# Rescheduling the layer-norm-2 gap scaling and row normalisation inside the vector engine's token step

A Trainium2 kernel in raw Bass, reviewed for correctness before it was run.

## The reference

~~~python
import numpy as np
import jax
import jax.numpy as jnp
def _softmax(x, axis=-1):
    return jax.nn.softmax(x, axis=axis)
def _gelu(x):
    return jax.nn.gelu(x, approximate=True)
def _silu(x):
    return jax.nn.silu(x)
def _sigmoid(x):
    return jax.nn.sigmoid(x)
def _layernorm(x, axis=-1, eps=1e-05):
    m = jnp.mean(x, axis=axis, keepdims=True)
    v = jnp.var(x, axis=axis, keepdims=True)
    return (x - m) / jnp.sqrt(v + eps)
def _scatter_add(tgt, idx, src, axis=0):
    return tgt.at[idx].add(src)
def _segment_sum(src, seg, n):
    return jax.ops.segment_sum(src, seg, n)
kernel_name = 'mk_vit_tower_d1_tok_img512_r4_ed41d7'
def setup_inputs(seed: int=0):
    np.random.seed(seed)
    _w = jnp.asarray
    def _rec_inputs():
        import jax
        import jax.numpy as jnp
        _rk = jax.random.key(seed)
        x = -0.000190493 + 0.999948 * jax.random.normal(jax.random.fold_in(_rk, 1), (64, 2, 104, 104), jnp.float32)
        return x
    x = _rec_inputs()
    def _L0_tok_setup():
        import jax, jax.numpy as jnp
        import numpy as np
        HP = 4
        PATCH = 8
        EPS = 1e-07
        def _shifts(x):
            h, w = (x.shape[2], x.shape[3])
            pad2 = ((0, 0), (0, 0))
            left_up = jnp.pad(x[:, :, HP:, :w - HP], pad2 + ((0, HP), (HP, 0)))
            right_up = jnp.pad(x[:, :, HP:, HP:], pad2 + ((0, HP), (0, HP)))
            left_down = jnp.pad(x[:, :, :h - HP, :w - HP], pad2 + ((HP, 0), (HP, 0)))
            right_down = jnp.pad(x[:, :, :h - HP, HP:], pad2 + ((HP, 0), (0, HP)))
            return (left_up, right_up, left_down, right_down)
        key = jax.random.key(seed)
        k1, k2, k3, k4 = jax.random.split(key, 4)
        B, C, S = (128, 2, 104)
        embed_dim = 128
        x = jax.random.normal(k1, (B, C, S, S), dtype=jnp.float32)
        gamma = 1.0 + 0.05 * jax.random.normal(k2, (10, S, S), dtype=jnp.float32)
        beta = 0.05 * jax.random.normal(k3, (10, S, S), dtype=jnp.float32)
        W = 0.02 * jax.random.normal(k4, (embed_dim, 10, PATCH, PATCH), dtype=jnp.float32)
        b = jnp.zeros((embed_dim,), dtype=jnp.float32)
        return {'x': x, 'gamma': gamma, 'beta': beta, 'W': W, 'b': b}
    _L0_tok_all = _L0_tok_setup()
    _L0_tok_in = {k: v for k, v in _L0_tok_all.items() if k in ('gamma', 'beta', 'W', 'b')}
    del _L0_tok_all
    def _L0_attn_setup():
        import jax, jax.numpy as jnp
        import numpy as np
        HEADS = 8
        DIM_HEAD = 64
        NB_FEATURES = 64
        DIM = 128
        key = jax.random.key(seed)
        ks = jax.random.split(key, 4)
        b, n = (2, 2048)
        x = jax.random.normal(ks[0], (b, n, DIM), jnp.float32)
        Wqkv = jax.random.normal(ks[1], (3 * HEADS * DIM_HEAD, DIM), jnp.float32) / np.sqrt(DIM).astype(np.float32)
        Wout = jax.random.normal(ks[2], (DIM, HEADS * DIM_HEAD), jnp.float32) / np.sqrt(HEADS * DIM_HEAD).astype(np.float32)
        bout = jnp.zeros((DIM,), jnp.float32)
        proj = jax.random.normal(ks[3], (NB_FEATURES, DIM_HEAD), jnp.float32) / np.sqrt(DIM_HEAD).astype(np.float32)
        return {'x': x, 'Wqkv': Wqkv, 'Wout': Wout, 'bout': bout, 'proj': proj}
    _L0_attn_all = _L0_attn_setup()
    _L0_attn_in = {k: v for k, v in _L0_attn_all.items() if k in ('Wqkv', 'Wout', 'bout', 'proj')}
    del _L0_attn_all
    def _L0_ffn_setup():
        import jax, jax.numpy as jnp
        import numpy as np
        B, S, D, F, E, K = (4, 512, 128, 512, 8, 2)
        key = jax.random.key(seed)
        kx, kg, kw, kv, k2 = jax.random.split(key, 5)
        scale = 0.02
        return {'x': jax.random.normal(kx, (B, S, D), dtype=jnp.float32), 'Wg': jax.random.normal(kg, (D, E), dtype=jnp.float32) * scale, 'W': jax.random.normal(kw, (E, D, F), dtype=jnp.float32) * scale, 'V': jax.random.normal(kv, (E, D, F), dtype=jnp.float32) * scale, 'W2': jax.random.normal(k2, (E, F, D), dtype=jnp.float32) * scale}
    _L0_ffn_all = _L0_ffn_setup()
    _L0_ffn_in = {k: v for k, v in _L0_ffn_all.items() if k in ('Wg', 'W', 'V', 'W2')}
    del _L0_ffn_all
    return {'x': x, 'L0_tok_gamma': _L0_tok_in['gamma'], 'L0_tok_beta': _L0_tok_in['beta'], 'L0_tok_W': _L0_tok_in['W'], 'L0_tok_b': _L0_tok_in['b'], 'L0_attn_Wqkv': _L0_attn_in['Wqkv'], 'L0_attn_Wout': _L0_attn_in['Wout'], 'L0_attn_bout': _L0_attn_in['bout'], 'L0_attn_proj': _L0_attn_in['proj'], 'L0_ffn_Wg': _L0_ffn_in['Wg'], 'L0_ffn_W': _L0_ffn_in['W'], 'L0_ffn_V': _L0_ffn_in['V'], 'L0_ffn_W2': _L0_ffn_in['W2']}
def reference(x, L0_tok_gamma, L0_tok_beta, L0_tok_W, L0_tok_b, L0_attn_Wqkv, L0_attn_Wout, L0_attn_bout, L0_attn_proj, L0_ffn_Wg, L0_ffn_W, L0_ffn_V, L0_ffn_W2):
    import jax
    import jax.numpy as jnp
    def _L0_tok_ref(x, gamma, beta, W, b):
        import jax, jax.numpy as jnp
        import numpy as np
        HP = 4
        PATCH = 8
        EPS = 1e-07
        def _shifts(x):
            h, w = (x.shape[2], x.shape[3])
            pad2 = ((0, 0), (0, 0))
            left_up = jnp.pad(x[:, :, HP:, :w - HP], pad2 + ((0, HP), (HP, 0)))
            right_up = jnp.pad(x[:, :, HP:, HP:], pad2 + ((0, HP), (0, HP)))
            left_down = jnp.pad(x[:, :, :h - HP, :w - HP], pad2 + ((HP, 0), (HP, 0)))
            right_down = jnp.pad(x[:, :, :h - HP, HP:], pad2 + ((HP, 0), (0, HP)))
            return (left_up, right_up, left_down, right_down)
        lu, ru, ld, rd = _shifts(x)
        concat = jnp.concatenate((x, lu, ru, ld, rd), axis=1)
        mean = jnp.mean(concat, axis=(1, 2, 3), keepdims=True)
        var = jnp.var(concat, axis=(1, 2, 3), keepdims=True)
        normed = (concat - mean) * jax.lax.rsqrt(var + EPS)
        normed = normed * gamma[None] + beta[None]
        y = jax.lax.conv_general_dilated(normed, W, window_strides=(PATCH, PATCH), padding='VALID', dimension_numbers=('NCHW', 'OIHW', 'NCHW'))
        y = y + b[None, :, None, None]
        B, E = (y.shape[0], y.shape[1])
        y = y.reshape(B, E, -1).transpose(0, 2, 1)
        return y
    def _L0_attn_ref(x, Wqkv, Wout, bout, proj):
        import jax, jax.numpy as jnp
        import numpy as np
        HEADS = 8
        DIM_HEAD = 64
        NB_FEATURES = 64
        DIM = 128
        b, n, _ = x.shape
        scale = DIM_HEAD ** (-0.5)
        qkv = jnp.einsum('bnd,ed->bne', x, Wqkv)
        q, k, v = jnp.split(qkv, 3, axis=-1)
        to_heads = lambda t: t.reshape(b, n, HEADS, DIM_HEAD).transpose(0, 2, 1, 3)
        q = to_heads(q) * scale
        k = to_heads(k)
        v = to_heads(v)
        q_prime = jnp.exp(jnp.einsum('bhnd,fd->bhnf', q, proj))
        k_prime = jnp.exp(jnp.einsum('bhnd,fd->bhnf', k, proj))
        k_sum = k_prime.sum(axis=2)
        D = jnp.einsum('bhnf,bhf->bhn', q_prime, k_sum)
        D_inv = 1.0 / (D + 1e-06)
        context = jnp.einsum('bhmf,bhmd->bhfd', k_prime, v)
        out = jnp.einsum('bhnf,bhfd->bhnd', q_prime, context) * D_inv[..., None]
        out = out.transpose(0, 2, 1, 3).reshape(b, n, HEADS * DIM_HEAD)
        return jnp.einsum('bne,de->bnd', out, Wout) + bout
    def _L0_ffn_ref(x, Wg, W, V, W2):
        import jax, jax.numpy as jnp
        import numpy as np
        B, S, D, F, E, K = (4, 512, 128, 512, 8, 2)
        gate_logits = jnp.einsum('bsd,de->bse', x, Wg)
        topv, topi = jax.lax.top_k(gate_logits, K)
        w = jax.nn.softmax(topv, axis=-1)
        gw = jnp.sum(w[..., None] * jax.nn.one_hot(topi, E, dtype=x.dtype), axis=-2)
        y = jnp.zeros_like(x)
        n_experts = W.shape[0]
        for e in range(n_experts):
            h = jax.nn.silu(jnp.einsum('bsd,df->bsf', x, W[e])) * jnp.einsum('bsd,df->bsf', x, V[e])
            y = y + gw[..., e:e + 1] * jnp.einsum('bsf,fd->bsd', h, W2[e])
        return y
    h = _L0_tok_ref(x, L0_tok_gamma, L0_tok_beta, L0_tok_W, L0_tok_b)
    h = h + _L0_attn_ref(_layernorm(h, axis=-1), L0_attn_Wqkv, L0_attn_Wout, L0_attn_bout, L0_attn_proj)
    h = h + _L0_ffn_ref(_layernorm(h, axis=-1), L0_ffn_Wg, L0_ffn_W, L0_ffn_V, L0_ffn_W2)
    return h
_drawn_inputs = setup_inputs
def setup_inputs(seed=0):
    import zlib
    import numpy as np
    out = dict(_drawn_inputs(seed))
    spreads = {'L0_tok_b': (0.0, 0.1), 'L0_attn_bout': (0.0, 0.1)}
    factors = {'L0_ffn_Wg': 4.482, 'L0_ffn_W': 3.89, 'L0_ffn_V': 3.853, 'L0_ffn_W2': 3.857}
    for name, (base, spread) in spreads.items():
        noise = np.random.default_rng([zlib.crc32(name.encode()), seed]).standard_normal(out[name].shape)
        drawn = base * np.exp(spread * noise) if base else spread * noise
        out[name] = jnp.asarray(drawn.astype(out[name].dtype))
    for name, factor in factors.items():
        out[name] = (out[name] * factor).astype(out[name].dtype)
    return out
~~~

## The kernel before

This version passed the check below.

Parts that the change does not touch are left out, as marked.

~~~python
from contextlib import ExitStack
import numpy as np
import concourse.bass as bass
from concourse import mybir
F32 = mybir.dt.float32
F32R = mybir.dt.float32r
U32 = mybir.dt.uint32
I32 = mybir.dt.int32
ALU = mybir.AluOpType
ACT = mybir.ActivationFunctionType
AX_X = mybir.AxisListType.X
B, C, S = 64, 2, 104
PATCH, HALF = 8, 4
NP1 = S // PATCH
NP2 = NP1 + 1
TOK = NP1 * NP1
D = 128
HEADS, DH, NF = 8, 64, 64
F, E = 512, 8
NTOK = B * TOK
GI = 8
NG = B // GI
R0, R1 = GI * NP1, GI * NP2
NPAIR = B // 2
PT = 2 * TOK
NCH, HEAD = 3, 128
TAIL = TOK - HEAD
COLS, ROWS = divmod(HEAD, NP1)
PLACES = [run for i in range(2) for run in (
    (i, 0, i, 0, COLS, 0, NP1), (i, COLS * NP1, i, COLS, 1, 0, ROWS),
    (2, 64 * i, i, COLS, 1, ROWS, NP1 - ROWS), (2, 64 * i + NP1 - ROWS, i, COLS + 1, NP1 - COLS - 1, 0, NP1))]
QW = 2 * HEAD + 64 + TAIL + 1
NTRASH = 4 * 128
SUMS = 32
PART = TOK // 2 + 2
FIRST = [0, TOK // 2]
NSTAT = 5 * C * S * S
TT = 256
CAP = NTOK + TT
TILES_E = -(-NTOK // TT)
NT = (2 * NTOK) // TT + E
RW = D + 2
QS = DH ** -0.5
_SEGS = dict(ident=128, sel44=R1, sel0=R1, wab=2, e127=HEADS * HEADS, iota8=8, iotacap=8,
# ... lines 45 to 50 left out
NCONST = _o
NKEPT = SEG["selr"][0]
# ... lines 53 to 86 left out
def at_least(eng, sem, value):
    if not (isinstance(value, int) and value <= 0):
        eng.wait_ge(sem, value)
def wait_alone(eng, met, *waits):
# ... lines 91 to 94 left out
def build(nc, x, gamma, beta, convw, convb, wqkv, wout, bout, proj, wg, ffw, ffv, ffw2, const, out):
    with ExitStack() as ctx:
        cst = ctx.enter_context(nc.sbuf_tensor("cst", [128, NKEPT], F32))
        counts = ctx.enter_context(nc.sbuf_tensor("counts", [128, E], F32))
        table = ctx.enter_context(nc.sbuf_tensor("table", [1, NT, 3], I32))
        wv_all = ctx.enter_context(nc.sbuf_tensor("wv_all", [128, E, 2, F], F32))
        sorted_rows = nc.dram_tensor("sorted_rows", [E * CAP + TT + NTRASH, RW], F32, kind="Internal").ap()
        bank = [ctx.enter_context(nc.psum_tensor(f"bank{i}", [128, 512], F32)) for i in range(8)]
        tokens(nc, x, gamma, beta, convw, convb, wqkv, wout, bout, proj, wg, ffw, ffv, ffw2, const, out, cst, counts, table,
               wv_all, sorted_rows, bank)
def tokens(nc, x, gamma, beta, convw, convb, wqkv, wout, bout, proj, wg, ffw, ffv, ffw2, const, out, cst, counts, table,
               wv_all, sorted_rows, bank):
    with ExitStack() as ctx:
        def sb(name, shape, dt=F32):
            return ctx.enter_context(nc.sbuf_tensor(name, shape, dt))
        def sem(name):
            return ctx.enter_context(nc.semaphore(name))
# ... lines 112 to 176 left out
        with ExitStack() as images:
            def sb_image(name, shape):
                return images.enter_context(nc.sbuf_tensor(name, shape, F32))
# ... lines 180 to 197 left out
        HALVES = [(0, 7), (7, NP1)]
        S_ = {}
# ... lines 200 to 227 left out
        def steps(eng, step):
            def group(g, first=False, fr=True, par=0):
                for k in range(4):
                    step(4 * g + k, k, g, par, True, not (first and k < 1), not (first and k < 2),
                         not (first and k < 3), fr)
            group(0, first=True)
            for g in range(1, NG - 1):
# ... lines 235 to 242 left out
        PIECES = [[(1, 0, 4)], [(0, 0, 4)], [(1, 4, 4)], [(1, 12, 2), (0, 12, 1)], [(0, 4, 4)], [(0, 8, 4)], [(1, 8, 4)]]
        NPIECE = len(PIECES)
        TURN = {1: [None, None, 0, 1], 2: [None, None, 2, 3], 3: [4, 5, 6, None]}
# ... lines 246 to 262 left out
        def _(sp):
# ... lines 264 to 285 left out
            def step(n, k, g, par, a, b, c, d, fr):
                if n == 0:
                    load_group(1)
                if k == 2 and g + 2 < NG:
                    load_group(g + 2)
                if n == 2:
# ... lines 292 to 315 left out
            for q in range(2):
                sp.wait_ge(s(f"scattered{q}"), NPAIR // 2 * 96)
            sp.wait_ge(s("table_ready"), 2)
            expert_sync(sp, "rows", 0)
        @block.tensor
        def _(pe):
# ... lines 322 to 327 left out
            def front_piece(G, f, at_bank=0, ahead=0):
# ... lines 329 to 339 left out
                t.then_inc(s("front_t"), 1)
            def turn_maps(o_, t, half):
                for px in range(*HALVES[half]):
                    at = 5 * NP1 * (px - HALVES[half][0])
                    q = pe.transpose(o_[:, at:at + 5 * NP1], patched[t][:, px], ident[0:5 * NP1, 0:5 * NP1])
                return q
            pe.wait_ge(s("const_in"), 16)
            pe.wait_ge(s("gamma_patched"), 1)
            for half in range(2):
                turn_maps(bank[5 + half], 0, half).then_inc(s("gamma_mm"), 1)
            image_stats(0)
            pe.wait_ge(s("wc_in"), 16)
# ... lines 352 to 396 left out
            def step(n, k, g, par, a, b, c, d, fr):
                mb, mc, md = n - 1, n - 2, n - 3
                pb, pc, pd = (k + 1) % 2, k % 2, (k + 1) % 2
                def front(i):
                    if fr and k in TURN and TURN[k][i] is not None:
                        front_piece(g + 1, TURN[k][i])
                def broadcast(j):
# ... lines 404 to 463 left out
                for j in range(NCH):
                    if b:
# ... lines 466 to 469 left out
                        k_tokens(j)
                    if c and j < 2:
                        pe.wait_ge(s("qn_done"), 4 * mc + j + 1)
                        broadcast(j + 2)
# ... lines 474 to 482 left out
                for i in range(2):
                    if c:
# ... lines 485 to 488 left out
                        if i == 1:
                            t.then_inc(s("out_done"), 1)
                    if d and i == 1:
                        pe.wait_ge(s("before_step"), NCH * (md + 1))
                        if a:
# ... lines 494 to 521 left out
                front(3)
                if fr and k == 0:
                    image_stats(g + 1)
                if b:
# ... lines 526 to 556 left out
        def _(ve):
# ... lines 558 to 577 left out
                ve.wait_ge(s("colsum_ready"), 4 * (G + 1))
                sums = colsum[:].rearrange("p (s e) -> p e s", e=2)
                ve.tensor_scalar(part[:, 2:4], sums[:, 0], K("wab")[0:R1, 0:1], None, ALU.mult).then_inc(s("part_a"), 1)
                ve.wait_ge(s("part_a"), G + 1)
                at_least(ve, s("imgstat_done"), G)
                ve.scalar_tensor_tensor(out=part[:, 0:2], in0=sums[:, 1], scalar=K("wab")[0:R1, 1:2], in1=part[:, 2:4],
                                        op0=ALU.mult, op1=ALU.add).then_inc(s("part_ready"), 1)
            def image_var(G):
                ve.wait_ge(s("imgstat_done"), G + 1)
                ve.tensor_copy(imgstat[:], image_sum[:, :].rearrange("p (l s) -> p l s", l=2)).then_inc(s("imgstat_read"), 1)
                ve.wait_ge(s("imgstat_read"), G + 1)
                ve.tensor_tensor(imgtmp[:], imgstat[:, :, 0], imgstat[:, :, 0], ALU.mult).then_inc(s("mean_squared"), 1)
                ve.wait_ge(s("mean_squared"), G + 1)
                ve.tensor_tensor(imgvar[:], imgstat[:, :, 1], imgtmp[:], ALU.subtract).then_inc(s("imgvar_ready"), 1)
            def image_shift(G):
                ve.wait_ge(s("imgrstd_ready"), G + 1)
                ve.scalar_tensor_tensor(out=imgshift[:], in0=imgstat[:, :, 0], scalar=-1.0, in1=imgrstd[:],
                                        op0=ALU.mult, op1=ALU.mult).then_inc(s("imgshift_ready"), 1)
                ve.wait_ge(s("imgshift_ready"), G + 1)
                for at, lo in ((0, 0), (NP2 - 1, HALF)):
                    ve.tensor_copy(nrm44[:, at].rearrange("p (k i) -> p k i", i=PATCH)[:, :, lo:lo + HALF],
                                   imgshift[:, 0:1].unsqueeze(2).to_broadcast([R1, C * PATCH, HALF])).then_inc(s("pads_normal"), 1)
            ve.wait_ge(s("const_in"), 16)
            image_parts(0)
            for half, (lo, hi) in enumerate(HALVES):
                ve.wait_ge(s("gamma_mm"), half + 1)
                ve.tensor_copy(gam[:, :, lo:hi].rearrange("p g x y -> p x g y"),
                               bank[5 + half][:, 0:5 * NP1 * (hi - lo)].rearrange("p (x g y) -> p x g y", x=hi - lo, g=5)
                               ).then_inc(s("gam_copied"), 1)
            image_var(0)
            ve.wait_ge(s("wc_mm"), 1)
            ve.tensor_copy(wct[:, 0:4].rearrange("p g k -> p (g k)"), bank[1][:, :]).then_inc(s("wc_copied"), 1)
            image_shift(0)
            ve.wait_ge(s("wc_mm"), 2)
            ve.tensor_copy(wct[:, 4], bank[2][:, 0:128]).then_inc(s("wc_copied"), 1)
            ve.wait_ge(s("pj_mm"), 1)
            for h in range(2):
                ve.tensor_copy(pjT[64 * h:64 * h + 64, 64 * h:64 * h + 64], bank[4][64 * h:64 * h + 64, 0:64]).then_inc(s("pj_copied"), 1)
            ve.wait_ge(s("wo_mm"), 1)
            for h in range(2):
                ve.tensor_copy(woT[64 * h:64 * h + 64, :, h], bank[3][64 * h:64 * h + 64, :].rearrange("p (j n) -> p j n", j=4)
                               ).then_inc(s("wo_copied"), 1)
            def front_piece(G, f, par, at_bank=0):
                ve.wait_ge(s("front_t"), NPIECE * G + f + 1)
                at = 0
                for kind, px0, w in PIECES[f]:
                    n_ = (NP1, NP2)[kind]
                    src = bank[at_bank][:, at:at + GI * n_ * w].rearrange("p (x b y) -> p x b y", x=w, b=GI)
                    at += GI * n_ * w
                    for q, dy, dx in ([(0, 0, 0)] if kind == 0 else [(1, 1, 0), (2, 1, 1), (3, 0, 0), (4, 0, 1)]):
                        lo, hi = max(px0 - dx, 0), min(px0 + w - dx, NP1)
                        if lo >= hi:
                            continue
                        i0 = lo + dx - px0
                        dst = patches[:, par, q].rearrange("p b (x y) -> p x b y", y=NP1)
                        t = ve.tensor_tensor(dst[:, lo:hi], src[:, i0:i0 + hi - lo, :, dy:dy + NP1],
                                             gam[:, q, lo:hi].unsqueeze(2).to_broadcast([128, hi - lo, GI, NP1]), ALU.mult)
                t.then_inc(s("front_evac"), 1)
            def norm_stats(src, which, m, stat, agg):
                for ch in range(NCH):
                    ve.bn_stats(bns[:, which, ch], src(ch)).then_inc(stat, 1)
                wait_alone(ve, setup_met, (stat, NCH * m + NCH))
                for ch in range(NCH):
                    ve.bn_aggr(mv[:, which, ch], bns[:, which, ch]).then_inc(agg, 1)
            for f in range(NPIECE):
                front_piece(0, f, 0, (0, 7)[f % 2])
                if f == 0:
                    ve.wait_ge(s("qkv_in"), 16)
                    for j in range(4):
                        t = ve.tensor_scalar(wv_c[:, j], qkv_raw[:, 2, j], qkv_raw[:, 2, j, D - 1:D], None, ALU.subtract)
                    t.then_inc(s("wv_centred"), 1)
            for t, scale in ((0, QS), (1, 1.0)):
                ve.wait_ge(s("qk_high"), t + 1)
                hi, lo = ((wqp, wkp)[t][:, a_] for a_ in range(2))
                ve.scalar_tensor_tensor(out=lo, in0=bank[4 + t][:, :], scalar=scale, in1=hi.bitcast(F32),
                                        op0=ALU.mult, op1=ALU.subtract).then_inc(s("qk_low"), 1)
            ve.wait_ge(s("cbeta_mm"), 1)
            ve.wait_ge(s("bias_in"), 32)
            ve.tensor_scalar(cbeta[:], bank[2][:, 0:TOK], convb_sb[:, 0:1], None, ALU.add).then_inc(s("cbeta_ready"), 1)
            ve.tensor_copy(ident_gate[:, 0:D], ident)
            for which, square in enumerate((ones, tri)):
                ve.tensor_copy(whole_numbers[:, which], square).then_inc(s("rank_squares"), 1)
            ve.wait_ge(s("gate_mean"), 1)
            ve.scalar_tensor_tensor(out=ident_gate[:, D:], in0=bank[2][:, 256:256 + E], scalar=-1.0 / D, in1=wg_sb[:],
                                    op0=ALU.mult, op1=ALU.add).then_inc(s("gate_centred"), 1)
            ve.wait_ge(s("sel_in"), 16)
            ve.tensor_copy(pick_head[:], selr[0:104].rearrange("p (i j f) -> p i j f", i=2, j=4)).then_inc(s("pick_copied"), 1)
            ve.tensor_copy(wvo[:, :, D:], K("e127").rearrange("p (h g) -> p h g", h=HEADS)).then_inc(s("wvo_ready"), 1)
            ve.wait_ge(s("cbeta_ready"), 1)
            def step(n, k, g, par, a, b, c, d, fr):
                mb, mc, md = n - 1, n - 2, n - 3
                pb, pc, pd = (k + 1) % 2, k % 2, (k + 1) % 2
                half = lambda off: 2 * g + (k + off) // 2
                def front(i):
                    if fr and k in TURN and TURN[k][i] is not None:
                        if TURN[k][i] == 0:
                            at_least(ve, s("conv_done"), 4 * g)
                        front_piece(g + 1, TURN[k][i], 1 - par)
                def normalise(j):
                    ve.wait_ge(s("bc_done"), 4 * mc + j + 1)
                    q = qf[:, pc, j].rearrange("p (i t) -> p i t", i=2)
                    ve.tensor_tensor(q, q, bank[(7, 1)[j % 2]][:, 0:PT + 2].rearrange("p (i t) -> p i t", i=2)[:, :, 0:TOK],
                                     ALU.mult).then_inc(s("qn_done"), 1)
                if not a:
                    lo_low(ve, n - NPAIR, 0)
                if d:
                    ve.wait_ge(s("ln2_rstd"), md + 1)
                    at_least(ve, s(f"scattered{pd}"), 96 * half(-3))
                    ve.tensor_tensor(gaps[:], gap[:], rstd[:, 1], ALU.mult).then_inc(s("gap_ready"), 1)
                def normal_rows():
                    for ch in range(NCH):
                        t = ve.tensor_scalar(xrow[:, pd, 0, ch, 0:D], h2[:, pd, ch], mv[:, 1, ch, 0:1],
                                             rstd[:, 1, ch:ch + 1], ALU.subtract, ALU.mult)
                    t.then_inc(s("ln2_x"), 1)
                if d and not a:
                    normal_rows()
                if c:
                    ve.wait_ge(s("d8_done"), mc + 1)
                    ve.tensor_scalar(dsum[:], bank[7][:, 0:PART], 1e-6, None, ALU.add).then_inc(s("dsum_ready"), 1)
                    ve.wait_ge(s("dsum_ready"), mc + 1)
                    ve.reciprocal(rden[:], dsum[:]).then_inc(s("rden_whole"), 1)
                    ve.wait_ge(s("rden_whole"), mc + 1)
                    def high(u):
                        return rparts[64 * u:64 * u + 64, FIRST[u]:(FIRST[1], TOK + 1)[u]]
                    def whole(u):
                        return rden[64 * u:64 * u + 64, 0:(FIRST[1], PART)[u]]
                    for u in range(2):
                        t = ve.tensor_copy(high(u), whole(u))
                    t.then_inc(s("rden_high"), 1)
                    ve.wait_ge(s("rden_high"), mc + 1)
                    for u in range(2):
                        t = ve.tensor_tensor(rparts[64 - 64 * u:128 - 64 * u, FIRST[u]:(FIRST[1], TOK + 1)[u]], whole(u),
                                             high(u).bitcast(F32), ALU.subtract)
                    t.then_inc(s("rden_ready"), 1)
                if a:
                    ve.wait_ge(s("conv_done"), n + 1)
                    at_least(ve, s("h2t_done"), n - 3)
                    for part, tok in ((heads, slice(0, HEAD)), (tails, slice(HEAD, TOK))):
                        t = ve.tensor_tensor(part(h1T[:, k]), by_image(bank[1][:, 0:PT])[:, :, tok],
                                             cbeta[:, tok].unsqueeze(1).to_broadcast([128, 2, tok.stop - tok.start]), ALU.add)
                    t.then_inc(s("h1_ready"), 1)
                if fr and k == 1:
                    image_shift(g + 1)
                if c:
                    normalise(0)
                if a:
                    ve.wait_ge(s("h1t_done"), n + 1)
                    norm_stats(lambda ch: bank[2][:, D * ch:D * ch + D], 0, n, s("ln1_bn"), s("ln1_mv"))
                if c:
                    normalise(1)
                if not a:
                    lo_low(ve, n - NPAIR, 1)
                front(0)
                if c:
                    normalise(2)
                if a:
                    ve.wait_ge(s("ln1_rstd"), n + 1)
                    at_least(ve, s("g_done"), 2 * (n - 1))
                    for ch in range(NCH):
                        t = ve.tensor_scalar(xtok[:, pc, ch], bank[2][:, D * ch:D * ch + D], mv[:, 0, ch, 0:1],
                                             rstd[:, 0, ch:ch + 1], ALU.subtract, ALU.mult)
                    t.then_inc(s("ln1_x"), 1)
                if c:
                    normalise(3)
                if d and a:
                    normal_rows()
                if d:
                    choose(md)
                front(1)
                if a:
                    ve.wait_ge(s("xt_done"), n + 1)
                    ve.memset(xtok[:, pc, :, D - 1:D], 1.0).then_inc(s("x_ones"), 1)
                    ve.wait_ge(s("xT_high"), n + 1)
                    ve.tensor_tensor(xT[:, pc, 1], bank[3][:, 0:NCH * 128], xT[:, pc, 0].bitcast(F32), ALU.subtract
                                     ).then_inc(s("xT_low"), 1)
                if not a:
                    lo_low(ve, n - NPAIR, 2)
                if d:
                    place(md, pd, 96 * half(-3))
                if c:
                    ve.wait_ge(s("out_done"), mc + 1)
                    for part, tok in ((heads, slice(0, HEAD)), (tails, slice(HEAD, TOK))):
                        t = ve.scalar_tensor_tensor(out=part(h1T[:, (k + 2) % 4]), in0=by_image(bank[7][:, 0:PT])[:, :, tok],
                                                    scalar=bout_sb[:, 0:1], in1=part(h1T[:, (k + 2) % 4]), op0=ALU.add, op1=ALU.add)
                    t.then_inc(s("attn_added"), 1)
                if fr and k == 0:
                    image_parts(g + 1)
                front(2)
                if c:
                    ve.wait_ge(s("h2_copied"), mc + 1)
                    norm_stats(lambda ch: h2[:, pc, ch], 1, mc, s("ln2_bn"), s("ln2_mv"))
                    best(mc)
                front(3)
                if fr and k == 0:
                    image_var(g + 1)
            def best(m):
                ve.tensor_copy(logit[:], h2_rows[:, :, D:]).then_inc(s("logit_read"), 1)
                wait_alone(ve, setup_met, (s("logit_read"), m + 1))
                for ch in range(NCH):
                    ve.max(top[:, ch], logit[:, ch]).then_inc(s("top_ready"), 1)
                ve.wait_ge(s("top_ready"), NCH * m + NCH)
                ve.tensor_tensor(gap[:], top[:, :, 1], top[:, :, 0], ALU.subtract).then_inc(s("gap_whole"), 1)
                ve.wait_ge(s("gap_whole"), m + 1)
            def choose(m):
                for ch in range(NCH):
                    t = ve.max_index(topi[:, ch], top[:, ch], logit[:, ch])
                t.then_inc(s("topi_ready"), 1)
                ve.wait_ge(s("topi_ready"), m + 1)
                ve.tensor_tensor(topf[:], topi[:, :, 0:2], K("dup").rearrange("p (c j) -> p c j", c=NCH), ALU.add
                                 ).then_inc(s("topf_ready"), 1)
                ve.wait_ge(s("topf_ready"), m + 1)
                for j in range(2):
                    t = ve.tensor_tensor(pick[:, j], K("iota8").unsqueeze(1).to_broadcast([128, NCH, E]),
                                         topf[:, :, j:j + 1].to_broadcast([128, NCH, E]), ALU.is_equal)
                t.then_inc(s("pick_ready"), 1)
                ve.wait_ge(s("pick_ready"), m + 1)
                ve.tensor_tensor(both[:], pick[:, 0], pick[:, 1], ALU.add).then_inc(s("both_ready"), 1)
                ve.wait_ge(s("both_ready"), m + 1)
                for ch in range(NCH):
                    ve.tensor_tensor(before[:, ch + 1], before[:, ch].bitcast(F32), both[:, ch].bitcast(F32), ALU.add
                                     ).then_inc(s("before_step"), 1)
                    if ch < NCH - 1:
                        ve.wait_ge(s("before_step"), NCH * m + ch + 1)
                ve.wait_ge(s("before_step"), NCH * m + NCH)
            def place(m, p, scattered):
                ve.wait_ge(s("egap_ready"), m + 1)
                ve.tensor_scalar(esum[:], egap[:], 1.0, None, ALU.add).then_inc(s("esum_ready"), 1)
                ve.wait_ge(s("esum_ready"), m + 1)
                ve.reciprocal(xrow[:, p, 0, :, D], esum[:]).then_inc(s("w0_ready"), 1)
                ve.wait_ge(s("w0_ready"), m + 1)
                ve.tensor_tensor(xrow[:, p, 1, :, D], egap[:], xrow[:, p, 0, :, D], ALU.mult).then_inc(s("w1_ready"), 1)
                ve.wait_ge(s("rank_done"), m + 1)
                rank = ranks[:, :].rearrange("p (c e) -> p c e", c=NCH + 1)
                ve.tensor_tensor(slots[:], rank[:, 0:NCH], K("iotacap").unsqueeze(1).to_broadcast([128, NCH, E]), ALU.add
                                 ).then_inc(s("slots_ready"), 1)
                ve.tensor_copy(counts[:], rank[:, NCH]).then_inc(s("counts_ready"), 1)
                ve.tensor_copy(before[:, 0], before[:, NCH].bitcast(F32)).then_inc(s("rank_read"), 1)
                ve.wait_ge(s("slots_ready"), m + 1)
                ve.tensor_tensor(pslot[:], slots[:].unsqueeze(1).to_broadcast([128, 2, NCH, E]), pick[:], ALU.mult).then_inc(s("pslot_ready"), 1)
                ve.wait_ge(s("pslot_ready"), m + 1)
                ve.tensor_reduce(slotf[:], pslot[:], AX_X, ALU.add).then_inc(s("slotf_ready"), 1)
                ve.wait_ge(s("slotf_ready"), m + 1)
                at_least(ve, s(f"scattered{p}"), scattered)
                ve.tensor_tensor(sloti[:, p], slotf[:], K("junk").rearrange("p (q j c) -> p q j c", q=2, j=2)[:, p], ALU.add
                                 ).then_inc(s("sloti_ready"), 1)
            steps(ve, step)
            link = [0]
            def chain(q):
                link[0] += 1
                q.then_inc(s("table_step"), 1)
                ve.wait_ge(s("table_step"), link[0])
            ve.wait_ge(s("counts_ready"), NPAIR)
            chain(ve.tensor_tensor(endf[:], counts[0:1], K("iotacap")[0:1], ALU.add))
            ve.tensor_copy(ends[:], endf[:]).then_inc(s("ends_ready"), 1)
            chain(ve.tensor_tensor(has[:], counts[0:1].unsqueeze(2).to_broadcast([1, E, TILES_E]),
                                   K("steps")[0:1].unsqueeze(1).to_broadcast([1, E, TILES_E]), ALU.is_gt))
            chain(ve.tensor_reduce(tiles[:], has[:], AX_X, ALU.add))
            chain(ve.tensor_tensor(upto[:], tiles[:].unsqueeze(1).to_broadcast([1, E, E]),
                                   K("incl")[0:1].rearrange("p (a b) -> p a b", a=E), ALU.mult))
            chain(ve.tensor_reduce(cum[:], upto[:], AX_X, ALU.add))
            chain(ve.tensor_tensor(past[:], K("tile")[0:1].unsqueeze(2).to_broadcast([1, NT, E]),
                                   cum[:].unsqueeze(1).to_broadcast([1, NT, E]), ALU.is_ge))
            chain(ve.tensor_tensor(pastn[:], past[:], tiles[:].unsqueeze(1).to_broadcast([1, NT, E]), ALU.mult))
            chain(ve.tensor_reduce(owner[:], past[:], AX_X, ALU.add))
            chain(ve.tensor_reduce(first_tile[:], pastn[:], AX_X, ALU.add))
            chain(ve.tensor_tensor(inner[:], K("tile")[0:1], first_tile[:], ALU.subtract))
            chain(ve.tensor_scalar(base[:], owner[:], float(CAP), None, ALU.mult))
            chain(ve.scalar_tensor_tensor(out=row[:], in0=inner[:], scalar=float(TT), in1=base[:], op0=ALU.mult, op1=ALU.add))
            ve.tensor_scalar(table[:, :, 0], row[:], float(E * CAP), None, ALU.min).then_inc(s("table_ready"), 1)
            ve.tensor_scalar(table[:, :, 1], owner[:], float(E - 1), None, ALU.min).then_inc(s("table_ready"), 1)
            chain(ve.tensor_scalar(full[:], owner[:], float(E), 32.0, ALU.is_lt, ALU.mult))
            chain(ve.tensor_tensor(alike[:, 1:], owner[:, 1:], owner[:, 0:NT - 1], ALU.is_equal))
            chain(ve.tensor_tensor(inner[:, 1:], alike[:, 1:], full[:, 1:], ALU.mult))
            ve.tensor_copy(table[:, 0:1, 2], K("lag")[0:1, 0:1])
            ve.tensor_tensor(table[:, 1:, 2], K("lag")[0:1, 1:], inner[:, 1:], ALU.subtract).then_inc(s("table_ready"), 1)
            expert_vector(ve)
        @block.scalar
        def _(ac):
            def copy_edges(G):
                ac.wait_ge(s("raw_in"), 16 * NRAW * (G + 1))
                rows = raw44[:].rearrange("p c k x -> p (c k) x")
                for e_, lo in ((0, 0), (1, S - HALF)):
                    ac.activation(edges[:, :, e_], rows[:, :, lo:lo + HALF], ACT.Copy).then_inc(s("edges_ready"), 1)
            def image_sums(G):
                at_least(ac, s("front_t"), NPIECE * G)
                at_least(ac, s("norm_done"), 3 * G)
                at_least(ac, s("part_ready"), G)
                copy_edges(G)
                ac.activation(nrm44[:, 0:NP1].rearrange("p x n -> p (x n)"), raw44[:].rearrange("p c k x -> p (c k x)"), ACT.Copy,
                              accum_out=colsum[:, 0:1]).then_inc(s("colsum_ready"), 1)
                ac.wait_ge(s("edges_ready"), 2 * (G + 1))
                ac.activation(edge_out[:], edges[:], ACT.Copy, accum_out=colsum[:, 1:2]).then_inc(s("colsum_ready"), 1)
            def image_squares(G, summed=2):
                ac.wait_ge(s("edges_ready"), 2 * (G + 1))
# ... lines 872 to 901 left out
            ac.copy(patched[1].rearrange("p x (k i) -> p k x i", i=PATCH),
                    braw.rearrange("p c k (x i) -> p (c k) x i", i=PATCH)).then_inc(s("beta_patched"), 1)
            for half, (lo, hi) in enumerate(HALVES):
                ac.wait_ge(s("beta_mm"), half + 1)
                ac.copy(bT[:, :, lo:hi].rearrange("p g x y -> p x g y"),
                        bank[6][:, 0:5 * NP1 * (hi - lo)].rearrange("p (x g y) -> p x g y", x=hi - lo, g=5)
                        ).then_inc(s("beta_copied"), 1)
                ac.wait_ge(s("qk_mm"), half + 1)
                ac.mul((wqp, wkp)[half][:, 0], bank[4 + half][:, :], (QS, 1.0)[half]).then_inc(s("qk_high"), 1)
            for jj in range(2):
                ac.wait_ge(s("vo_mm"), jj + 1)
                ac.copy(wvo[:, 4 * jj:4 * jj + 4, 0:D], bank[(3, 1)[jj]][:, :].rearrange("p (h n) -> p h n", h=4)
                        ).then_inc(s("vo_copied"), 1)
            def step(n, k, g, par, a, b, c, d, fr):
                mb, mc, md = n - 1, n - 2, n - 3
                pb, pc, pd = (k + 1) % 2, k % 2, (k + 1) % 2
                def m_copy(f):
                    i, jj = f // 2, f % 2
# ... lines 920 to 936 left out
                if b:
                    at_least(ac, s("g_done"), 2 * mb)
                    for ch in range(NCH):
                        ac.wait_ge(s("k_mm"), NCH * mb + ch + 1)
                        ac.activation(kf[:, ch], bank[4 + ch % 2][:, :], ACT.Exp).then_inc(s("k_exp"), 1)
                if fr and k == 1:
                    image_norm(g + 1, 1)
                if not a:
                    lo_high(ac, n - NPAIR, 1)
                if d:
                    ac.wait_ge(s("gap_ready"), md + 1)
                    at_least(ac, s("w1_ready"), md)
                    ac.activation(egap[:], gaps[:], ACT.Exp).then_inc(s("egap_ready"), 1)
                if fr and k == 0:
                    image_sums(g + 1)
                if a:
                    ac.wait_ge(s("xt_done"), n + 1)
                    at_least(ac, s("k_mm"), NCH * (n - 1))
                    ac.copy(xT[:, pc, 0], bank[3][:, 0:NCH * 128]).then_inc(s("xT_high"), 1)
                if fr and k == 0:
                    image_squares(g + 1)
                if fr and k == 1:
                    image_norm(g + 1, 0)
                if not a:
# ... lines 961 to 980 left out
        def _(po):
            def root(dst, src, tmp, eps, half, v_done, r_done, turn):
                po.tensor_scalar(tmp, src, eps, 1.0, ALU.add, ALU.mult).then_inc(v_done, 1)
                po.wait_ge(v_done, turn + 1)
                po.tensor_tensor(dst, tmp, half, ALU.pow).then_inc(r_done, 1)
            def image_root(G):
                wait_alone(po, setup_met, (s("imgvar_ready"), G + 1), (s("norm_done"), 3 * G))
# ... lines 988 to 996 left out
            def step(n, k, g, par, a, b, c, d, fr):
                mb, mc, md = n - 1, n - 2, n - 3
                pb, pc, pd = (k + 1) % 2, k % 2, (k + 1) % 2
                if a:
                    wait_alone(po, setup_met, (s("ln1_mv"), NCH * (n + 1)), (s("ln1_x"), n))
                    root(rstd[:, 0], mv[:, 0, :, 1], vare[:, 0], 1e-5, K("mhalf")[:, 0:NCH], s("ln1_vare"), s("ln1_rstd"), n)
                def scatter(chunks, p=pd):
                    for ch in chunks:
                        for j in range(2):
                            po.indirect_dma_start(sorted_rows, bass.IndirectOffsetOnAxis(sloti[:, p, j, ch:ch + 1], 0),
                                                  xrow[:, p, j, ch], None).then_inc(s(f"scattered{p}"), 16)
                if a and n > 3:
                    wait_alone(po, setup_met, (s("sloti_ready"), md), (s("w1_ready"), md))
                    scatter(range(NCH), 1 - pd)
                late = n + 1 < NPAIR
                if d:
                    wait_alone(po, setup_met, (s("ln2_x"), md + 1), (s("tok_next"), md))
                    po.tensor_copy(xrow[:, pd, 1, :, 0:D], xrow[:, pd, 0, :, 0:D]).then_inc(s("row_ready"), 1)
                    for j in range(2):
                        po.tensor_copy(xrow[:, pd, j, :, D + 1], tokid[:]).then_inc(s("row_ready"), 1)
                    wait_alone(po, setup_met, (s("row_ready"), 3 * (md + 1)))
                    po.tensor_scalar(tokid[:], tokid[:], float(PT), 1.0, ALU.add, ALU.mult).then_inc(s("tok_next"), 1)
                if d and not late:
                    wait_alone(po, setup_met, (s("sloti_ready"), md + 1), (s("w1_ready"), md + 1))
                    scatter((0,))
                if c:
                    wait_alone(po, setup_met, (s("ln2_mv"), NCH * (mc + 1)), (s("ln2_x"), mc))
                    root(rstd[:, 1], mv[:, 1, :, 1], vare[:, 1], 1e-5, K("mhalf")[:, 0:NCH], s("ln2_vare"), s("ln2_rstd"), mc)
                if d and not late:
                    wait_alone(po, setup_met, (s("sloti_ready"), md + 1))
                    scatter((1, 2))
                if fr and k == 0:
                    image_root(g + 1)
            steps(po, step)
            expert_gpsimd(po)
def experts(nc, ctx, s, met, ffw2, out, K, ident, table, wv_all, sorted_rows, bank):
    def sb(name, shape, dt=F32):
        return ctx.enter_context(nc.sbuf_tensor(name, shape, dt))
# ... lines 1035 to 1071 left out
    def tensor(pe):
# ... lines 1073 to 1091 left out
        def down(t, p, e):
            pe.wait_ge(s("h_done"), 4 * t + 4)
            if isinstance(t, int) and t == 0:
                pe.wait_ge(s("w2_in"), 16 * E)
            at_least(pe, s("y_scaled"), t - 1)
# ... lines 1097 to 1114 left out
    PLACES_LOW = {(0, 1): (0, 2), (0, 2): (2, 4), (1, 0): (4, 6), (1, 1): (6, 8), (1, 2): (8, 10),
# ... lines 1116 to 1130 left out
    def scalar(ac):
# ... lines 1132 to 1140 left out
        def step(t, h, p, more, prev):
            for fc in range(4):
                if more and fc == 2:
                    copy_x(t + 1, h + p, 1 - p)
                    high_w(t + 1, 1 - p)
# ... lines 1146 to 1199 left out
    def gpsimd(po):
        def add(t, h, p):
            if not (isinstance(t, int) and t == 0):
                others = po.value_load(table[0:1, bass.ds(t, 1), 2], min_val=16, max_val=16 + 32 * NT)
                wait_alone(po, met, (s("y_scaled"), t + 1), (s(f"added{p}"), 32 * h + 16), (s(f"added{1 - p}"), others))
# ... lines 1205 to 1221 left out
_INS = ["x", "L0_tok_gamma", "L0_tok_beta", "L0_tok_W", "L0_tok_b", "L0_attn_Wqkv", "L0_attn_Wout", "L0_attn_bout",
        "L0_attn_proj", "L0_ffn_Wg", "L0_ffn_W", "L0_ffn_V", "L0_ffn_W2"]
def kernel(**inputs):
# ... lines 1225 to 1230 left out
    for name in _INS:
        a = _np.ascontiguousarray(inputs[name])
        arrays[f"in_{name}"] = a
        args.append(nc.dram_tensor(f"in_{name}", a.shape, _mybir.dt.from_np(a.dtype), kind="ExternalInput").ap())
    c = constants()
    arrays["in_const"] = c
    args.append(nc.dram_tensor("in_const", c.shape, F32, kind="ExternalInput").ap())
    args.append(nc.dram_tensor("out_rows", (NTOK + TT, D), F32, kind="ExternalOutput").ap())
# ... lines 1239 to 1242 left out
~~~

## The change

The vector engine's step starts with work for the tile three steps back, and that work holds up attention and convolution work other engines wait for. The change splits it into `scaled_gaps`, now issued after `h1_ready`, and `normal_rows`, now issued after `front(2)` and just before the next layer-norm-2 statistics. The wait for the earlier scatter moves into `normal_rows`, beside the row writes. The draining steps, with no new tile, keep the old order.

~~~diff
--- before.py
+++ after.py
@@ -679,18 +679,19 @@
                     ve.tensor_tensor(q, q, bank[(7, 1)[j % 2]][:, 0:PT + 2].rearrange("p (i t) -> p i t", i=2)[:, :, 0:TOK],
                                      ALU.mult).then_inc(s("qn_done"), 1)
                 if not a:
                     lo_low(ve, n - NPAIR, 0)
-                if d:
+                def scaled_gaps():
                     ve.wait_ge(s("ln2_rstd"), md + 1)
-                    at_least(ve, s(f"scattered{pd}"), 96 * half(-3))
                     ve.tensor_tensor(gaps[:], gap[:], rstd[:, 1], ALU.mult).then_inc(s("gap_ready"), 1)
                 def normal_rows():
+                    at_least(ve, s(f"scattered{pd}"), 96 * half(-3))
                     for ch in range(NCH):
                         t = ve.tensor_scalar(xrow[:, pd, 0, ch, 0:D], h2[:, pd, ch], mv[:, 1, ch, 0:1],
                                              rstd[:, 1, ch:ch + 1], ALU.subtract, ALU.mult)
                     t.then_inc(s("ln2_x"), 1)
                 if d and not a:
+                    scaled_gaps()
                     normal_rows()
                 if c:
                     ve.wait_ge(s("d8_done"), mc + 1)
                     ve.tensor_scalar(dsum[:], bank[7][:, 0:PART], 1e-6, None, ALU.add).then_inc(s("dsum_ready"), 1)
@@ -715,8 +716,10 @@
                     for part, tok in ((heads, slice(0, HEAD)), (tails, slice(HEAD, TOK))):
                         t = ve.tensor_tensor(part(h1T[:, k]), by_image(bank[1][:, 0:PT])[:, :, tok],
                                              cbeta[:, tok].unsqueeze(1).to_broadcast([128, 2, tok.stop - tok.start]), ALU.add)
                     t.then_inc(s("h1_ready"), 1)
+                if d and a:
+                    scaled_gaps()
                 if fr and k == 1:
                     image_shift(g + 1)
                 if c:
                     normalise(0)
@@ -738,10 +741,8 @@
                                              rstd[:, 0, ch:ch + 1], ALU.subtract, ALU.mult)
                     t.then_inc(s("ln1_x"), 1)
                 if c:
                     normalise(3)
-                if d and a:
-                    normal_rows()
                 if d:
                     choose(md)
                 front(1)
                 if a:
@@ -762,8 +763,10 @@
                     t.then_inc(s("attn_added"), 1)
                 if fr and k == 0:
                     image_parts(g + 1)
                 front(2)
+                if d and a:
+                    normal_rows()
                 if c:
                     ve.wait_ge(s("h2_copied"), mc + 1)
                     norm_stats(lambda ch: h2[:, pc, ch], 1, mc, s("ln2_bn"), s("ln2_mv"))
                     best(mc)
~~~

## The check

The check is the build for the chip, then a run in the instruction-level simulator with its race detector on. The run must end, and the outputs must be finite and agree with the reference within bounds. The ways it can end:

A. it passes
B. a data race: two accesses to the same memory (SBUF, PSUM or DRAM) that nothing orders, a PSUM bank conflict among them
C. a semaphore race: a wait that different increments can meet, or an increment or clear that is not ordered with a wait and can change what the wait sees
D. deadlock or hang: instructions wait on each other for ever, whether the build finds the cycle, the simulator stops, or the run times out
E. NaN or inf turns up in an output or on the way
F. wrong values: finite, but they differ from the reference by more than the check allows
G. a read of memory that was never written or still holds another tile's data, or an access out of bounds
H. the build refuses the kernel: no space, an operand or instruction that the hardware rules do not allow, or a check of the builder such as low-precision accumulation
I. the chip stops the program with an error

## The review, before the run

**`xrow` against the scatters (least trust).** `xrow` has two slots. Pool's scatter reads `xrow[:, p, j, ch]`, all `RW = D + 2` columns, and signals `scattered{p}`: six DMAs, 96 per tile. The vector engine writes columns `0:D` of row 0 in `normal_rows`. In `place` it writes column D of both rows: `ve.reciprocal(xrow[:, p, 0, :, D], esum[:])`, then the `w1_ready` multiply into `xrow[:, p, 1, :, D]`.

Before the change, `at_least(ve, s(f"scattered{pd}"), 96 * half(-3))` stood at the head of the step and covered all of these writes. Now, when `a` holds, it sits in `normal_rows`, after `choose`, `front(1)`, `place` and `front(2)`. `place` has its own `at_least(ve, s(f"scattered{p}"), scattered)`, but only before the `sloti` write. Both column D writes come earlier.

With numbers, take n = 5, so md = 2 and pd = 0.
- Slot 0 last held tile 0. Pool scatters tile 0 in its step 4, under `if a and n > 3`.
- The required value is 96 * floor(2/2) = 96.
- In vector step 5, the waits before the reciprocal include `d8_done`, `conv_done`, `ln2_rstd`, `ln1_rstd`, `xt_done`, `xT_high`, `bc_done` and `egap_ready`. None is a scatter DMA's completion.
- `ln2_rstd` and `ln1_rstd` come from Pool after it issued the scatter, which shows issue only. By the Trainium skill's "DMA: Bandwidth & Descriptors", data movement is complete only at the full semaphore increment.
- The vector waits in step 4 concern slot 1. Sync's visible scatter wait is at the end of the phase.

The write of column D is therefore unordered with tile 0's DMA reads. This repeats for every md from 2 to 28. In practice most of a step separates them, so values may well survive, but a happens-before detector should report it.

**Other `xrow` columns.** Pool's copy into row 1 and the token-id column wait for `ln2_x` at md+1, which follows the moved scatter wait. These are safe.

**`sloti`.** Its own wait in `place` still guards it.

**Scatter counts.** `half(-3)` is floor(md/2), the number of earlier tiles in that slot, so the threshold is right and reachable. While `a` holds, tile md-2 is issued in Pool step n-1, before anything in Pool that needs the late `ln2_x`.

**`h2`.** `normal_rows` reads slot `pd` while tile mc is copied into slot `pc`. Slot `pd` is overwritten one step later, after that step's `attn_added`, which follows `normal_rows` in vector program order. Safe as far as the shown code goes.

**`mv`, `rstd`.** `bn_aggr` for mc comes after `normal_rows` on the same engine, with the `ln2_bn` wait between. Pool's next write of `rstd[:, 1]` waits for `ln2_x` at mc, which equals md+1. Safe.

**`gap`, `gaps`, `egap`.** `scaled_gaps` reads `gap` before `best(mc)` overwrites it. The ACT read of the previous `gaps` ended before `egap_ready`, awaited in the previous `place`. Safe.

**Deadlock.** ACT waits for `gap_ready` before the `xT` copy. The vector engine signals it before it waits for `xT_high` or `egap_ready`. `scaled_gaps` needs only the previous step's Pool root. Pool stalls longer on `ln2_x`, but the vector engine needs nothing later from Pool before `normal_rows`. In step 31, `place` precedes `normal_rows`, so Pool's `sloti_ready` wait is met too. No cycle found.

**Drain steps.** With `a` false, `normal_rows` still precedes `place`, so its wait still covers column D.

**Semaphores, shapes, numerics.** No increment is added or removed. Operands, dtypes and arithmetic are unchanged, and nothing unwritten is read.

The remaining doubt is whether an omitted line gives an indirect order from scatter completion to the vector engine, or whether the detector lets the DMA's source read pass.

Chances: A 13%, B 79%, C 2%, D 3%, E 0.5%, F 1.5%, G 0.5%, H 0.3%, I 0.2%.

Forecast: B.

## The result

The version failed with a data race.

~~~text
RaceCondition: Single-core race (core 0)
WRITE(xrow_all) without proper synchronization with prior op READ(xrow_all) that updates scattered0 to 16, but this WRITE only waited on scattered0 >= 0. The prior op is SDMA packets on SWDGE queue 0 (qPoolDynamic) engines 0,1,2,3,4,5,6,7,8,9,10,11,12,13,14,15 (#10 on engine 0).
Prior Instruction I-11625 :  PL DMACopy out=[dt.float32@sorted_rows_set:[[130, 89344], [1, 130]]] in=[dt.float32@xrow_all_set:[[2080, 128], [1, 130]], dt.uint32@sloti_set:[[12, 128], [1, 1]], R[Pool_last_index_11623]] queue=qPoolDynamic mode=Copy oob_is_err=True cce_op=AluOpType.bypass single_packet=False ant_dge_precooked=False  update:S[scattered0]+=16
Current Instruction I-6227 : DVE Reciprocal wait:S[esum_ready]>=3 out=[dt.float32@xrow_all_set+128:[[2080, 128], [130, 3]]] in=[dt.float32@esum_set:[[3, 128], [1, 3]]]  update:S[w0_ready]++1
~~~

## The repair

A later version passed the same check. Against the failing version:

~~~diff
--- before.py
+++ after.py
@@ -798,35 +798,35 @@
                 ve.wait_ge(s("both_ready"), m + 1)
                 for ch in range(NCH):
                     ve.tensor_tensor(before[:, ch + 1], before[:, ch].bitcast(F32), both[:, ch].bitcast(F32), ALU.add
                                      ).then_inc(s("before_step"), 1)
                     if ch < NCH - 1:
                         ve.wait_ge(s("before_step"), NCH * m + ch + 1)
                 ve.wait_ge(s("before_step"), NCH * m + NCH)
             def place(m, p, scattered):
                 ve.wait_ge(s("egap_ready"), m + 1)
+                at_least(ve, s(f"scattered{p}"), scattered)
                 ve.tensor_scalar(esum[:], egap[:], 1.0, None, ALU.add).then_inc(s("esum_ready"), 1)
                 ve.wait_ge(s("esum_ready"), m + 1)
                 ve.reciprocal(xrow[:, p, 0, :, D], esum[:]).then_inc(s("w0_ready"), 1)
                 ve.wait_ge(s("w0_ready"), m + 1)
                 ve.tensor_tensor(xrow[:, p, 1, :, D], egap[:], xrow[:, p, 0, :, D], ALU.mult).then_inc(s("w1_ready"), 1)
                 ve.wait_ge(s("rank_done"), m + 1)
                 rank = ranks[:, :].rearrange("p (c e) -> p c e", c=NCH + 1)
                 ve.tensor_tensor(slots[:], rank[:, 0:NCH], K("iotacap").unsqueeze(1).to_broadcast([128, NCH, E]), ALU.add
                                  ).then_inc(s("slots_ready"), 1)
                 ve.tensor_copy(counts[:], rank[:, NCH]).then_inc(s("counts_ready"), 1)
                 ve.tensor_copy(before[:, 0], before[:, NCH].bitcast(F32)).then_inc(s("rank_read"), 1)
                 ve.wait_ge(s("slots_ready"), m + 1)
                 ve.tensor_tensor(pslot[:], slots[:].unsqueeze(1).to_broadcast([128, 2, NCH, E]), pick[:], ALU.mult).then_inc(s("pslot_ready"), 1)
                 ve.wait_ge(s("pslot_ready"), m + 1)
                 ve.tensor_reduce(slotf[:], pslot[:], AX_X, ALU.add).then_inc(s("slotf_ready"), 1)
                 ve.wait_ge(s("slotf_ready"), m + 1)
-                at_least(ve, s(f"scattered{p}"), scattered)
                 ve.tensor_tensor(sloti[:, p], slotf[:], K("junk").rearrange("p (q j c) -> p q j c", q=2, j=2)[:, p], ALU.add
                                  ).then_inc(s("sloti_ready"), 1)
             steps(ve, step)
             link = [0]
             def chain(q):
                 link[0] += 1
                 q.then_inc(s("table_step"), 1)
                 ve.wait_ge(s("table_step"), link[0])
             ve.wait_ge(s("counts_ready"), NPAIR)
~~~

## Which parts matter

Each of these was run through the same check:

- only the part of the repair at lines 807 to 807 (from `ve.tensor_scalar(esum[:], egap[:], 1.0, None, ALU.add).then_inc(s("esu`) of the failing version: passed the check
- only the part of the repair at lines 823 to 823 (from `at_least(ve, s(f"scattered{p}"), scattered)`) of the failing version: failed with a data race, as before

## Why

**The lines.** The failing version moved `at_least(ve, s(f"scattered{pd}"), 96 * half(-3))` from the head of the step into `normal_rows`. When `a` holds, `normal_rows` now runs after `front(2)`, which is after `place`. `place` itself writes `xrow`, in column D of both rows:

- `ve.reciprocal(xrow[:, p, 0, :, D], esum[:])`
- `ve.tensor_tensor(xrow[:, p, 1, :, D], egap[:], xrow[:, p, 0, :, D], ALU.mult)`

The only scatter wait inside `place` stood below both, just before the `sloti` write. The old wait at the head had covered these two writes as well as the rows it was moved beside.

**How the message arises.** The Reciprocal waits for `esum_ready` >= 3. `place` waits for `m + 1`, so m = 2. That is n = 5, with g = 1, k = 1 and pd = (1 + 1) % 2 = 0.

The slot's last user was tile 0. Pool scatters it in its step n = 4, under `if a and n > 3`, with slot 1 - pd = 0 and `sloti_ready` >= md = 1. The first of its six DMAs raises `scattered0` to 16, as the message says. Its source is `xrow_all` at offset 0, run `[1, 130]`, so it reads elements 0 to 129. The Reciprocal writes from offset 128, three elements at step 130. They share element 128, the weight column of chunk 0.

The value that should have been awaited is 96 * half(-3) = 96 * (2 + (-2)//2) = 96. In vector program order nothing had yet waited on `scattered0`. For md = 0 the threshold was 0, which `at_least` skips, and md = 1 uses slot 1. Hence "this WRITE only waited on scattered0 >= 0".

The waits on Pool's `ln2_rstd` and `ln1_rstd` do not help. They show that Pool had issued the DMAs, not that the DMAs had finished reading.

**The repair.** Line 807 puts `at_least(ve, s(f"scattered{p}"), scattered)` near the top of `place`, ahead of both column D writes. That line alone passed. Removing the old wait at line 823 alone failed with a data race as before. So the insertion is the whole cure. The deletion only drops a wait on the same semaphore and value that has become redundant.

This is a cure, not a silenced check. The threshold counts six DMAs of 16 each. At m = 2 only tile 0's six can bring `scattered0` to 96, because Pool's scatter for tile 2 first waits for tile 2's `w1_ready` and `sloti_ready`. The vector engine therefore cannot pass until every scatter read of tile 0 from that slot is complete.

The other parts of the change play no direct part in this race. `scaled_gaps` writes `gaps`, not `xrow`. The drain steps keep `normal_rows` ahead of `place`, so its wait still covers column D there.

**Not settled.** The message names only one pair. By the code, the `w1_ready` multiply has the same fault, and it recurs for md = 2 to 28 while `a` holds, but no run reports those pairs separately. Whether any value came out wrong is not shown. After the repair, the wait in `normal_rows` looks redundant when `a` holds; removing it there was not run.

## On a chip

It could do harm: a scatter DMA that is late could pick up the later tile's expert weight from column D and store it in the earlier tile's sorted row, with no error raised. That rests on the code and on the Trainium skill's "DMA: Bandwidth & Descriptors", by which only the full semaphore increment shows a DMA complete. No run shows a wrong value, and the work between the two accesses may hide the fault most of the time.

## The review in hindsight

The review named the cause and chose the right letter. The deciding step was to list every write that the moved wait used to cover, rather than only the rows it was moved beside: "`place` has its own `at_least(ve, s(f"scattered{p}"), scattered)`, but only before the `sloti` write. Both column D writes come earlier."

Its worked case, n = 5, md = 2, slot 0 and threshold 96, is the one in the tool's message: `esum_ready` >= 3 on the Reciprocal and `scattered0` on tile 0's DMA. It also closed the tempting indirect order, by noting that `ln2_rstd` and `ln1_rstd` prove issue and not completion.

Its closing doubt, whether an omitted line gives an indirect order or the detector lets the DMA's source read pass, is answered by the result: neither held for the reported pair. No real flaw shows in the argument.

## What to carry to other kernels

When a wait is moved later, list every write to the guarded buffer between its old and new place, including single columns written inside helper functions. A helper's own wait on the same semaphore protects only what follows it, so check its position against each write in the helper. A signal that the issuing engine raises after issuing a DMA, without waiting for it, does not show that the DMA has read its source; look for a wait on the full count of the DMA's own semaphore, and check which DMAs can add to that count.
